# A change to a kernel

A Trainium2 kernel in Tile. Each change is traced through the code before it is run; then its result is given, and at the end why.

## The inputs

From the reference program:

~~~python
kernel_name = 'mk_gnn_resnorm_d1_gnn_r8_3df9fb'
_drawn_inputs = setup_inputs
def setup_inputs(seed: int=0):
    np.random.seed(seed)
    _w = jnp.asarray
    def _rec_inputs():
        import jax
        import jax.numpy as jnp
        _gk = jax.random.key(seed)
        x = -0.0006008 + 1.001 * jax.random.normal(jax.random.fold_in(_gk, 1), (6250, 128), jnp.float32)
        src = jax.random.randint(jax.random.fold_in(_gk, 2), (100000,), 0, 6250, jnp.int32)
        dst = jax.random.randint(jax.random.fold_in(_gk, 3), (100000,), 0, 6250, jnp.int32)
        _o = jnp.argsort(dst, stable=True)
        src = src[_o]
        dst = dst[_o]
        edge_attr_128 = 0.000167468 + 1.0002 * jax.random.normal(jax.random.fold_in(_gk, 11), (100000, 128), jnp.float32)
        return (x, src, dst, edge_attr_128)
    x, src, dst, edge_attr_128 = _rec_inputs()
    def _L0_gnn_setup():
        import jax, jax.numpy as jnp
        import numpy as np
        N_NODES = 2500
        N_EDGES = 40000
        D = 128
        LN_EPS = 1e-05
        key = jax.random.key(seed)
        k1, k2, k3, k4 = jax.random.split(key, 4)
        x = jax.random.normal(k1, (N_NODES, D), dtype=jnp.float32)
        edge_index = jax.random.randint(k2, (2, N_EDGES), 0, N_NODES, dtype=jnp.int64)
        edge_attr = jax.random.normal(k3, (N_EDGES, D), dtype=jnp.float32)
        W = jax.random.normal(k4, (3 * D, D), dtype=jnp.float32) / np.sqrt(3 * D)
        b = jnp.zeros((D,), dtype=jnp.float32)
        gamma = jnp.ones((D,), dtype=jnp.float32)
        beta = jnp.zeros((D,), dtype=jnp.float32)
        return {'x': x, 'edge_index': edge_index, 'edge_attr': edge_attr, 'W': W, 'b': b, 'gamma': gamma, 'beta': beta}
    _L0_gnn_all = _L0_gnn_setup()
    _L0_gnn_in = {k: v for k, v in _L0_gnn_all.items() if k in ('W', 'b', 'gamma', 'beta')}
    del _L0_gnn_all
    return {'x': x, 'src': src, 'dst': dst, 'edge_attr_128': edge_attr_128, 'L0_gnn_W': _L0_gnn_in['W'], 'L0_gnn_b': _L0_gnn_in['b'], 'L0_gnn_gamma': _L0_gnn_in['gamma'], 'L0_gnn_beta': _L0_gnn_in['beta']}
def setup_inputs(seed=0):
    import zlib
    import numpy as np
    out = dict(_drawn_inputs(seed))
    spreads = {'L0_gnn_b': (0.0, 0.1), 'L0_gnn_gamma': (1.0, 0.2), 'L0_gnn_beta': (0.0, 0.1)}
    factors = {}
    for name, (base, spread) in spreads.items():
        noise = np.random.default_rng([zlib.crc32(name.encode()), seed]).standard_normal(out[name].shape)
        drawn = base * np.exp(spread * noise) if base else spread * noise
        out[name] = jnp.asarray(drawn.astype(out[name].dtype))
    for name, factor in factors.items():
        out[name] = (out[name] * factor).astype(out[name].dtype)
    return out
~~~

## The kernel

This version passes the check below. Parts that the changes do not touch are left out, as marked.

~~~python
from contextlib import ExitStack
import concourse.bass as bass
import concourse.tile as tile
from concourse import mybir
from concourse._compat import with_exitstack
from concourse.masks import make_identity
F32 = mybir.dt.float32
BF16 = mybir.dt.bfloat16
F16 = mybir.dt.float16
I32 = mybir.dt.int32
AF = mybir.ActivationFunctionType
ALU = mybir.AluOpType
AX = mybir.AxisListType
P = 128
D = 128
LN_EPS = 1e-5
# ... lines 17 to 20 left out
NB, BN = 50, 125
RUN = 8
NPAD = 6400
PT = 4
# ... lines 25 to 30 left out
SPLITS = [(168, 4, 320, [12, 24, 44, 44, 44]),
# ... lines 32 to 39 left out
FN = 2
# ... lines 41 to 43 left out
XG = 4
ROW = 132
ACW = 130
MAGIC = 12582912.0
BIG = 1.0e4
def first_tiles():
    out = [0]
    for n, _, _, _ in SPLITS:
# ... lines 52 to 54 left out
def dram_ap(t, offset, ap):
    return bass.AP(tensor=t.tensor, offset=t.offset + offset, ap=ap)
# ... lines 57 to 60 left out
def flat(t):
    return t.rearrange("p t d -> p (t d)")
def fast_path(ctx, tc, io, bad_d):
    nc = tc.nc
    first_tile = first_tiles()
    const = ctx.enter_context(tc.tile_pool(name="const", bufs=1))
    dram = ctx.enter_context(tc.tile_pool(name="dram", bufs=1, space=bass.MemoryType.DRAM))
    psum = ctx.enter_context(tc.tile_pool(name="psum", bufs=1, space=bass.MemoryType.PSUM))
# ... lines 69 to 75 left out
    sorted_d = [dram.tile([NB * k * P + 2 * (n - k) * P, ROW], F32, name=f"sorted{s}")
                for s, (n, k, _, _) in enumerate(SPLITS)]
    tabs = ctx.enter_context(tc.tile_pool(name="tabs", bufs=1))
    place_pool = ctx.enter_context(tc.tile_pool(name="place", bufs=1))
    edge = ctx.enter_context(tc.tile_pool(name="edge", bufs=2))
    early = ExitStack()
    setup = early.enter_context(tc.tile_pool(name="setup", bufs=1))
    proj_pool = early.enter_context(tc.tile_pool(name="proj", bufs=2))
    xT_of = {}
    def load_x(g, k, queue=nc.sync):
        xT = proj_pool.tile([P, XG * P], F32, name="xT", bufs=3)
        n = min(XG * P, (NPAD, TABLES[2][1])[k] - g * XG * P)
        queue.dma_start(xT[:, :n], io[("xT", "xN")[k]][:, g * XG * P:g * XG * P + n])
        xT_of[g, k] = xT
# ... lines 90 to 95 left out
    w_in = io["W"].rearrange("(k p) d -> p k d", p=P)
    src_i = setup.tile([P, TILES], I32, name="src_i")
    dst_i = setup.tile([HALF, 2, PT * P], I32, name="dst_i")
    base_i = setup.tile([1, PIECES], I32, name="base_i")
    eps = const.tile([P, 1], F32, name="eps")
    nc.vector.memset(eps, LN_EPS)
# ... lines 102 to 105 left out
    nc.sync.dma_start(gamma_row, dram_ap(io["gamma"], 0, [[0, 1], [1, D]]))
    load_x(0, 1, nc.scalar)
    nc.sync.dma_start(src_i[:, :8 * n0], io["srcT"][:, :8 * n0])
    nc.scalar.dma_start(w3[:, 2, :], w_in[:, 2, :])
    nc.sync.dma_start(dst_i, io["dstC"])
    nc.scalar.dma_start(base_i, io["base"])
    warm = const.tile([P, 1], F32, name="warm")
    nc.scalar.activation(warm, eps, AF.Sqrt)
    order.close()
    def late_loads():
        nc.scalar.dma_start(w3[:, 0, :], w_in[:, 0, :])
        for t, v in ((b_bc, io["b"]), (beta_bc, io["beta"]), (gamma_bc, io["gamma"])):
            nc.scalar.dma_start(t, dram_ap(v, 0, [[0, P], [1, D]]))
    iota_i = const.tile([P, P], I32, name="iota_i")
    nc.gpsimd.iota(iota_i, pattern=[[1, P]], base=0, channel_multiplier=0)
    part_i = const.tile([P, 1], I32, name="part_i")
# ... lines 122 to 124 left out
    row_i = setup.tile([2, P], I32, name="row_i")
# ... lines 126 to 136 left out
    before = const.tile([P, P], BF16, name="before")
# ... lines 138 to 141 left out
    def constants():
# ... lines 143 to 146 left out
        nc.vector.tensor_scalar(before, iota_row, part, None, op0=ALU.is_gt)
        for i in range(2):
            nc.gpsimd.tensor_scalar(over_w[:, i:i + 1], part, (i + 1) * WN - 0.5, float(WN),
                                    op0=ALU.is_gt, op1=ALU.mult)
# ... lines 151 to 157 left out
    def clear(s, p0, n, queue):
        _, k, f, _ = SPLITS[s]
        parts = 2 * (k * P - f) // RUN
        return queue.dma_start(
            dram_ap(sorted_d[s], 2 * (p0 * k * P + f) * ROW,
                    [[RUN * ROW, parts], [2 * k * P * ROW, n], [1, RUN * ROW]]),
            row_bc(flat(empty[:parts, :, :]), n))
# ... lines 165 to 168 left out
    bias = const.tile([P, D], F32, name="bias")
    sgn_row = const.tile([1, D], F32, name="sgn_row")
    sgn_h = const.tile([1, D], BF16, name="sgn_h")
    def signs():
        nc.vector.tensor_scalar(sgn_row, gamma_row, 0.0, 2.0, op0=ALU.is_ge, op1=ALU.mult)
# ... lines 174 to 176 left out
        nc.scalar.copy(sgn, spread[:, 0, :])
        return spread[:, 0, :]
    def weights(j0, j1, signs=sgn):
        nc.vector.tensor_reduce(wsum[:, j0:j1], w3[:, j0:j1, :], axis=AX.X, op=ALU.add)
        nc.vector.tensor_scalar(wmean[:, j0:j1], wsum[:, j0:j1], 1.0 / D, None, op0=ALU.mult)
        for j in range(j0, j1):
            nc.vector.scalar_tensor_tensor(w[:, j, :], w3[:, j, :], wmean[:, j:j + 1], signs,
                                           op0=ALU.subtract, op1=ALU.mult)
    def edge_weights():
        nc.scalar.activation(w[:, 2, :], w3[:, 2, :], AF.Identity, accum_out=wsum[:, 2:3])
        nc.scalar.activation(wmean[:, 2:3], wsum[:, 2:3], AF.Identity, scale=-1.0 / D)
        nc.scalar.activation(w[:, 2, :], w3[:, 2, :], AF.Identity, bias=wmean[:, 2:3])
        nc.gpsimd.tensor_tensor(w[:, 2, :], w[:, 2, :], sgn, op=ALU.mult)
    def biases():
        nc.vector.tensor_reduce(wsum[:, 3:4], b_bc.unsqueeze(1), axis=AX.X, op=ALU.add)
        nc.vector.tensor_scalar(wmean[:, 3:4], wsum[:, 3:4], 1.0 / D, None, op0=ALU.mult)
        nc.vector.scalar_tensor_tensor(bias, b_bc, wmean[:, 3:4], sgn, op0=ALU.subtract,
                                       op1=ALU.mult)
# ... lines 195 to 201 left out
    def source_nodes(t0, t1):
        c = slice(t0, t1)
        nc.vector.tensor_copy(src_f[:, c], src_i[:, c])
        nc.vector.tensor_scalar(sloc[:, c], src_f[:, c], 0.5, 1.0 / NB, op0=ALU.add, op1=ALU.mult)
        nc.vector.tensor_scalar(sloc[:, c], sloc[:, c], -0.5, MAGIC, op0=ALU.add, op1=ALU.add)
        nc.vector.tensor_scalar(sloc[:, c], sloc[:, c], -MAGIC, None, op0=ALU.add)
        nc.vector.scalar_tensor_tensor(bkt[:, c], sloc[:, c], -float(NB), src_f[:, c],
                                       op0=ALU.mult, op1=ALU.add)
        nc.vector.tensor_copy(bkt_h[:, c], bkt[:, c])
    def source_pairs(t0, t1):
        c = slice(t0, t1)
        nc.vector.tensor_scalar(src_f[:, c], bkt[:, c], 0.5, -0.25, op0=ALU.mult, op1=ALU.add)
        nc.vector.tensor_scalar(src_f[:, c], src_f[:, c], MAGIC, None, op0=ALU.add)
        nc.vector.tensor_scalar(src_f[:, c], src_f[:, c], -MAGIC, None, op0=ALU.add)
        for s, (_, k, _, _) in enumerate(SPLITS):
            u0, u1 = max(t0, first_tile[s]), min(t1, first_tile[s + 1])
            if u0 < u1:
                nc.vector.scalar_tensor_tensor(bkt[:, u0:u1], src_f[:, u0:u1],
                                               2.0 * k * P - 2.0, bkt[:, u0:u1],
                                               op0=ALU.mult, op1=ALU.add)
# ... lines 222 to 231 left out
    def windows(k):
        if k == 0:
            nc.gpsimd.tensor_copy(first_f, dst_i[:, :, 0])
            nc.gpsimd.tensor_scalar(first_f, first_f, -1.0, None, op0=ALU.mult)
        else:
            nc.scalar.activation(drel[:, k - 1, :], dst_i[:, k - 1, :], AF.Identity,
                                 bias=first_f[:, k - 1:k])
    def keep_windows():
        nc.sync.dma_start(drel_d.rearrange("(p h) e -> p (h e)", h=2), flat(drel))
    def check_windows():
        nc.vector.tensor_copy(flat(dst_f), flat(dst_i))
# ... lines 243 to 255 left out
    base_c = const.tile([1, PIECES], I32, name="base_c")
    pieces_of = list(zip(TABLE_FROM, TABLE_FROM[1:]))
    def bases(k):
        if 0 in k:
            nc.vector.tensor_copy(base_f, base_i)
        for i in k:
            (q0, q1), (lo, hi) = pieces_of[i], TABLES[i]
            nc.vector.tensor_scalar(base_t[:, q0:q1], base_f[:, q0:q1], float(lo), float(hi - WN),
                                    op0=ALU.max, op1=ALU.min)
            nc.vector.tensor_scalar(base_c[:, q0:q1], base_t[:, q0:q1], -float(lo), None,
# ... lines 266 to 273 left out
    def project(g, k):
# ... lines 275 to 277 left out
        xT = xT_of[g, k % 2]
# ... lines 279 to 281 left out
        for j in range(m):
            nc.tensor.matmul(ps[:, j, :], xT[:, j * P:(j + 1) * P], w[:, min(k, 1), :],
# ... lines 284 to 286 left out
        if k == 0:
            o = [xa[:, t0:t0 + m, i * D:(i + 1) * D] for i in range(3)]
            nc.vector.tensor_tensor(full, full, row_bc(bias, m), op=ALU.add)
            yield
        else:
            xb_t = proj_pool.tile([P, 3, XG, D], BF16, name="xb", bufs=4)
            o = [xb_t[:, i, :m, :] for i in range(3)]
        nc.scalar.copy(o[0], full)
# ... lines 295 to 297 left out
        nc.scalar.copy(o[1], full)
# ... lines 299 to 301 left out
        if k == 1:
            n0 = g * XG * P
            for (lo, hi), t in zip(TABLES[:3], xb_d):
                if lo <= n0 < hi:
                    np = min(P, (hi - n0) // XG)
                    nc.sync.dma_start(
                        dram_ap(t, (n0 - lo) * D, [[XG * D, np], [(hi - lo) * D, 3], [1, XG * D]]),
# ... lines 309 to 311 left out
        if k == 2:
            nc.sync.dma_start(
                dram_ap(xb_d[3], t0 * D, [[NB * D, P], [NPAD * D, 3], [1, m * D]]),
# ... lines 315 to 317 left out
    place_i = const.tile([P, TILES], I32, name="place_i")
    for r in room:
        nc.vector.memset(r, -1.0)
    def places(s, t0, T):
# ... lines 322 to 328 left out
        parts = [(0, NB)] if early else [(0, NB // 2), (NB // 2, NB)]
        for b0, b1 in parts:
            nc.vector.tensor_tensor(oh_v[:, b0:b1, :], row_bc(bkt_h[:, t0:t0 + T], b1 - b0),
                                    col_bc(iota_p[:, b0:b1], T), op=ALU.is_equal)
            yield
        for b0, b1 in parts:
            nc.vector.tensor_tensor_scan(flat(sc_v[:, b0:b1, :]), flat(oh_v[:, b0:b1, :]),
                                         zero_p.to_broadcast([P, (b1 - b0) * T]),
                                         sc_v[:, b0 - 1, T - 1:T] if b0 else 0.0,
# ... lines 338 to 352 left out
        for b0, b1 in parts:
            nc.vector.tensor_tensor(far_v[:, b0:b1, :], oh_v[:, b0:b1, :],
                                    col_bc(at[:, b0:b1], T), op=ALU.mult)
# ... lines 356 to 358 left out
        for b0, b1 in zip(cuts, cuts[1:]):
            nc.vector.tensor_tensor(sc_v[:, b0:b1, :], sc_v[:, b0:b1, :], oh_v[:, b0:b1, :],
                                    op=ALU.mult)
# ... lines 362 to 364 left out
        sums = counts
        pg = PG if T > 12 else 13
        for k, (wt, v) in enumerate(((ident_f16, far_v), (ident_h, sc_v))):
            for b in range(0, NB, pg):
                g = min(pg, NB - b)
                nc.tensor.matmul(sums[:, :g * T], wt, flat(v[:, b:b + g, :]),
# ... lines 371 to 373 left out
        nc.vector.tensor_reduce(pos, sums[:, :pg * T].rearrange("p (g t) -> p t g", g=pg),
                                axis=AX.X, op=ALU.add)
        nc.vector.scalar_tensor_tensor(place_i[:, t0:t0 + T], pos, 2.0, bkt[:, t0:t0 + T],
                                       op0=ALU.mult, op1=ALU.add)
# ... lines 378 to 382 left out
    def check_room(s):
        for s, r in [(s, room[s])]:
            _, k, f, _ = SPLITS[s]
# ... lines 386 to 388 left out
            nc.vector.tensor_scalar(lo, n, float(f), None, op0=ALU.is_lt)
            nc.vector.scalar_tensor_tensor(lo, n, float(k * P), lo, op0=ALU.is_gt, op1=ALU.add)
# ... lines 391 to 398 left out
    HS, DG = 8, 2
# ... lines 400 to 403 left out
    def edge_loads(q):
# ... lines 405 to 408 left out
        eT = edge.tile([P, DG * PT * P], F32, name="eT", bufs=3)
        db = edge.tile([P, DG * PT * P], BF16, name="db", bufs=3)
        for n in ([(0, g)] if q else [(i, 1) for i in range(g)]):
            c0, c1 = n[0] * PT * P, min((n[0] + n[1]) * PT * P, (TILES - t0) * P)
            nc.sync.dma_start(eT[:, c0:c1], io["eT"][:, t0 * P + c0:t0 * P + c1])
# ... lines 414 to 416 left out
            nc.sync.dma_start(
                db[:, c0:c1], dram_ap(drel_d, t0 * P + c0, [[0, P], [1, c1 - c0]]))
        held[q // DG] = (eT, db)
# ... lines 420 to 436 left out
    def edge_spread(q):
# ... lines 438 to 442 left out
        nc.scalar.copy(near, db)
# ... lines 444 to 455 left out
    def features(q):
        m = min(PT, TILES - q * PT)
        c0 = q % DG * PT * P
        eT = held[q // DG][0][:, c0:c0 + m * P]
        hp = psum.tile([P, PT, P], F32, name="hp", bufs=2)
        for j in range(m):
            at = slice(j * P, (j + 1) * P)
            pe(nc.tensor.matmul(hp[:, j, :], eT[:, at], w[:, 2, :], start=j == 0, stop=False,
# ... lines 464 to 475 left out
    def evict(s, q):
# ... lines 477 to 479 left out
        if q > 0:
            nc.scalar.copy(hs[:, :m, 0:D], hp[:, :m, :])
        nc.scalar.copy(hs[:, :m, D], sloc[:, t0:t0 + m])
        if q == 0:
            nc.scalar.copy(hs[:, :m, 0:D], hp[:, :m, :])
# ... lines 485 to 488 left out
    def scatters(n, tied):
        total, seen, at = sum(c for _, c in done), 0, []
# ... lines 491 to 513 left out
    def open_late():
        early.close()
        late["blk"] = ctx.enter_context(tc.tile_pool(name="blk", bufs=2))
        late["fin"] = ctx.enter_context(tc.tile_pool(name="fin", bufs=2))
        late["msg"] = [late["blk"].tile([P, KMAX, ACW], F32, name=f"msg{i}", bufs=1)
                       for i in range(MS)]
        for m in late["msg"]:
            nc.vector.memset(m[:, :, D:ACW], 1.0)
        for _ in range(BANKS["sel"]):
            sel = psum.tile([P, PT, P], F32, name="sel", bufs=BANKS["sel"])
            nc.tensor.matmul(flat(sel), ones_h, row_bc(ones_h, PT), start=True, stop=True)
    KMAX = 2 * max(k for _, k, _, _ in SPLITS)
# ... lines 526 to 529 left out
    def cuts():
        t = beta2
        nc.vector.tensor_tensor(g2, gamma_bc, sgn, op=ALU.mult)
        nc.vector.tensor_scalar(t, g2, 1.0e-30, None, op0=ALU.max)
        nc.vector.reciprocal(t, t)
        nc.vector.tensor_tensor(t, t, beta_bc, op=ALU.mult)
        nc.vector.tensor_scalar(t, t, -1.0, BIG, op0=ALU.mult, op1=ALU.min)
        nc.vector.tensor_scalar(cut, t, -BIG, None, op0=ALU.max)
        nc.vector.tensor_scalar(t, t, BIG, None, op0=ALU.is_lt)
        nc.vector.tensor_tensor(g2, g2, t, op=ALU.mult)
        nc.vector.tensor_tensor(beta2, beta_bc, t, op=ALU.mult)
    loaded = {}
    def load_pair(s, p):
        k = 2 * SPLITS[s][1]
        pair = late["blk"].tile([P, KMAX, ROW], F32, name="hl", bufs=4)
        nc.sync.dma_start(flat(pair[:, :k, :]),
                          dram_ap(sorted_d[s], p * k * P * ROW, [[k * ROW, P], [1, k * ROW]]))
        loaded[s, p] = pair
    class Pair:
        def __init__(self, s, p):
            self.s, self.p, self.k = s, p, 2 * SPLITS[s][1]
            self.msg = late["msg"][(s * NB // 2 + p) % MS]
            m = -(-self.k // -(-self.k // PT))
            self.groups = [(j0, min(m, self.k - j0)) for j0 in range(0, self.k, m)]
            self.sel, self.std, self.rstd = {}, {}, {}
# ... lines 555 to 570 left out
        def turned(self):
            nc.scalar.copy(self.ohn[:, :self.k, :], self.tr[:, :self.k, :])
        def seed(self, g, copy=nc.scalar.copy, name="sel"):
            j0, m = self.groups[g]
            self.sel[g] = psum.tile([P, PT, P], F32, name=name, bufs=BANKS[name])
            copy(self.sel[g][:, :m, :], self.hl[:, j0:j0 + m, 0:D])
# ... lines 577 to 594 left out
        def square(self, g):
# ... lines 596 to 601 left out
            std = blk.tile([P, PT], F32, name="std", bufs=4)
            nc.scalar.activation(std[:, :m], ss[:, :m], AF.Sqrt, bias=eps, scale=1.0 / D)
            self.std[g] = std
        def root(self, g):
            m = self.groups[g][1]
            self.rstd[g] = late["blk"].tile([P, PT], F32, name="rstd", bufs=4)
            nc.vector.reciprocal(self.rstd[g][:, :m], self.std[g][:, :m])
        def scale(self, g):
            j0, m = self.groups[g]
            rstd = self.rstd[g]
            last = self.s == n_split - 1
            for j in sorted(range(m), key=lambda j: j % 2 if last else 0):
                nc.vector.scalar_tensor_tensor(self.msg[:, j0 + j, 0:D], self.sel[g][:, j, :],
                                               rstd[:, j:j + 1], cut, op0=ALU.mult, op1=ALU.max)
        def sums(self):
# ... lines 617 to 619 left out
            for h in range(2):
                for j in range(h, k, 2):
                    pe(nc.tensor.matmul(self.pa[:, h, :], self.ohe[:, j, :], self.msg[:, j, :],
# ... lines 623 to 639 left out
    class Finish:
        def __init__(self, b0, n):
            self.b0, self.n, self.total = b0, n, None
        def load(self):
            self.xs = late["fin"].tile([P, FN, D], F32, name="xs", bufs=5)
            nc.sync.dma_start(flat(self.xs), io["xblk"][:, self.b0 * D:(self.b0 + self.n) * D])
        def begin(self):
            b0, n = self.b0, self.n
            self.result()
            nc.gpsimd.tensor_tensor(self.y, acc[:, b0:b0 + n, 0:D], row_bc(g2, n), op=ALU.mult)
            nc.gpsimd.tensor_tensor(self.y, self.y, self.xs, op=ALU.add)
        def result(self):
            if self.b0 < NB - LAST_Y:
                self.y = late["fin"].tile([P, FN, D], F32, name="y", bufs=5)
                return
            if "last_y" not in late:
                late["last_y"] = late["fin"].tile([P, LAST_Y, D], F32, name="last_y", bufs=1)
            at = self.b0 - (NB - LAST_Y)
            self.y = late["last_y"][:, at:at + self.n, :]
        def counts(self, n):
            for j in range(self.n):
                nc.vector.scalar_tensor_tensor(self.y[:, j, :], beta_p, n[:, j, :],
                                               self.y[:, j, :], op0=ALU.mult, op1=ALU.add)
        def last_sums(self, j, pa, new):
            if j == 0:
                self.total = late["fin"].tile([P, FN], F32, name="total", bufs=4)
                self.part = late["fin"].tile([P, FN, D], F32, name="part", bufs=1)
            nc.vector.tensor_tensor(self.part[:, j, :], pa[:, j, 0:D], g2, op=ALU.mult)
            nc.vector.scalar_tensor_tensor(self.y[:, j, :], new[:, j, :], 1.0,
                                           self.part[:, j, :], op0=ALU.mult, op1=ALU.add,
                                           accum_out=self.total[:, j:j + 1])
        def stats_block(self, j):
            y = self.y
            if self.total is None:
                self.total = late["fin"].tile([P, FN], F32, name="total", bufs=4)
            nc.vector.scalar_tensor_tensor(y[:, j, :], beta_p, acc[:, self.b0 + j, D:D + 1],
                                           y[:, j, :], op0=ALU.mult, op1=ALU.add,
# ... lines 677 to 680 left out
        def squares(self, var):
            fsq = late["fin"].tile([P, FN, D], F32, name="fsq")
            for j in range(self.n):
                nc.scalar.activation(fsq[:, j, :], self.y[:, j, :], AF.Square, scale=-float(D),
                                     bias=self.total[:, j:j + 1], accum_out=var[:, j:j + 1])
        def root(self):
            fin = late["fin"]
            var = fin.tile([P, FN], F32, name="var")
            self.squares(var)
            self.std = fin.tile([P, FN], F32, name="fstd", bufs=3)
            nc.scalar.activation(self.std, var, AF.Sqrt, bias=eps, scale=1.0 / D ** 3)
        def norm(self):
            fin = late["fin"]
            self.rstd = fin.tile([P, FN], F32, name="frstd", bufs=3)
            nc.vector.reciprocal(self.rstd, self.std)
        def moved(self):
            fin = late["fin"]
            self.shift = fin.tile([P, FN], F32, name="shift", bufs=3)
            nc.vector.scalar_tensor_tensor(self.shift, self.total, -1.0 / D, self.rstd,
                                           op0=ALU.mult, op1=ALU.mult)
        def end_block(self, j, engine):
            y = self.y
            if engine is nc.scalar:
                nc.scalar.activation(y[:, j, :], y[:, j, :], AF.Identity,
                                     bias=self.shift[:, j:j + 1], scale=self.rstd[:, j:j + 1])
            else:
                engine.tensor_scalar(y[:, j, :], y[:, j, :], self.rstd[:, j:j + 1],
                                     self.shift[:, j:j + 1], op0=ALU.mult, op1=ALU.add)
        def end(self, engine, queue):
            for j in range(self.n):
                self.end_block(j, engine)
            queue.dma_start(io["out"][:, self.b0 * D:(self.b0 + self.n) * D], flat(self.y))
    n_split = len(SPLITS)
    def run(g, n=1):
        for _ in range(n):
# ... lines 716 to 729 left out
    def turning(n):
        for _ in range(n):
            nc.tensor.matmul(flat(tr), ones_h, row_bc(ones_h, PT), start=True, stop=True)
# ... lines 733 to 776 left out
    others = {0: lambda: (late_loads(), load_x(0, 0), nc.sync.dma_start(
                  src_i[:, 8 * n0:], io["srcT"][:, 8 * n0:])), 1: lambda: bases(range(2, len(TABLES))),
# ... lines 779 to 810 left out
    FLOW = [(14, lambda x: x.add()), (11, second(lambda x: (x.root(1), x.scale(1)))),
            (9, lambda x: (x.root(0), x.scale(0))), (13, lambda x: x.sums()),
# ... lines 813 to 821 left out
    def work(n):
        nonlocal n_steps
        for _ in range(n):
# ... lines 825 to 853 left out
    for s, (n_tiles, _, _, _) in enumerate(SPLITS):
        p0, p1 = first_tile[s] // PT, -(-first_tile[s + 1] // PT)
        slots = p1 - p0
        for i in range(slots):
# ... lines 858 to 871 left out
            work(min(n, 1))
# ... lines 873 to 885 left out
            work(n - 1)
# ... lines 887 to 910 left out
    def roots(i):
        ss = squares_of(i)
        sq = late["blk"].tile([P, PT, P], F32, name="sq")
        for j in range(PT):
            nc.scalar.activation(sq[:, j, :], x[i].sel[0][:, j, :], AF.Square, scale=float(D),
                                 accum_out=ss[:, j:j + 1])
        c = PT + FN if at(i - 4) else PT
        std = late["blk"].tile([P, PT + FN], F32, name="std6", bufs=4)
        nc.scalar.activation(std[:, :c], ss[:, :c], AF.Sqrt, bias=eps, scale=1.0 / D ** 3)
        x[i].std[0] = std
    def head():
# ... lines 922 to 924 left out
        work(1)
# ... lines 926 to 935 left out
        work(4)
        x[3].ones()
    both = {name: late["fin"].tile([P, 2 * FN], F32, name=name + "4", bufs=1)
            for name in ("total", "var", "std", "rstd", "shift")}
    for j, g in enumerate((f[n - 4], f[n - 3])):
        g.total = both["total"][:, j * FN:(j + 1) * FN]
    def tail(i):
        x[i].pick(0)
        if i == 3:
            x[1].sums()
# ... lines 946 to 957 left out
        if i > 1:
            x[i - 1 if i > 2 else 0].sums()
# ... lines 960 to 966 left out
        elif at(i - 3):
            f[i - 3].squares(both["var"][:, 0:FN])
# ... lines 969 to 979 left out
        rstd = late["blk"].tile([P, PT + FN], F32, name="rstd6", bufs=4)
        nc.vector.reciprocal(rstd[:, :c], x[i].std[0][:, :c])
        x[i].rstd[0] = rstd
        if at(i - 4):
            f[i - 4].rstd = rstd[:, PT:]
# ... lines 985 to 1001 left out
    n_last = 4 * len(pairs) + LEAD + 14
    work(max(4 * len(pairs) - n_steps, 2))
    while waiting:
        scatters(1, True)
        work(2)
    for p in range(4):
        load_pair(s, p)
    spare_bank = []
    def warm(n, behind=False):
        if not spare_bank:
            spare_bank.append(psum.tile([P, PT, P], F32, name="tr", bufs=BANKS["tr"]))
        for i in range(n):
            w = nc.tensor.matmul(flat(spare_bank[0]), ones_h, row_bc(ones_h, PT), start=True,
                                 stop=True)
            if behind and i == 0:
                tc.add_manual_dep(w.ins, last_scatter[0], written, reason="keeps PE at work")
    nc.vector.tensor_copy(beta_p, beta2)
    while n_steps < n_last - 5:
        work(1)
        warm(1)
    warm(4, True)
    order.enter_context(tc.manual_schedule(engines={mybir.EngineType.Pool}))
    flag = nc.values_load(bad_d[0:1, 0:1], min_val=0, max_val=1 << 20,
                          skip_runtime_bounds_check_because="a sum of small counts")
    head()
    assert not steps_at and not others and all(cleared[s] == NB // 2 for s in cleared)
    for i in range(n):
        tail(i)
    new = x[n - 1].betas(f[n - 1].y)
    x[n - 1].sums()
    f[n - 3].squares(both["var"][:, FN:])
    nc.scalar.activation(both["std"], both["var"], AF.Sqrt, bias=eps, scale=1.0 / D ** 3)
    f[n - 2].stats()
    nc.vector.reciprocal(both["rstd"], both["std"])
    nc.vector.scalar_tensor_tensor(both["shift"], both["total"], -1.0 / D, both["rstd"],
                                   op0=ALU.mult, op1=ALU.mult)
    for j, g in enumerate((f[n - 4], f[n - 3])):
        g.rstd, g.shift = (both[v][:, j * FN:(j + 1) * FN] for v in ("rstd", "shift"))
    f[n - 4].end(nc.gpsimd, nc.sync)
    for j in range(FN):
        f[n - 3].end_block(j, nc.gpsimd)
    f[n - 2].root()
    for j in range(FN):
        f[n - 1].last_sums(j, x[n - 1].pa, new)
    f[n - 1].root()
    f[n - 2].norm()
    f[n - 2].moved()
    f[n - 2].end_block(0, nc.vector)
    f[n - 2].end_block(1, nc.scalar)
    f[n - 1].norm()
    f[n - 1].moved()
    f[n - 1].end_block(1, nc.scalar)
    f[n - 1].end_block(0, nc.vector)
    nc.scalar.dma_start(io["out"][:, (NB - LAST_Y) * D:], flat(late["last_y"]))
    order.close()
    return flag
@with_exitstack
def gnn_resnorm_kernel(ctx, tc, io):
    nc = tc.nc
    keep = ctx.enter_context(tc.tile_pool(name="keep", bufs=1))
    bad_t = keep.tile([1, 1], I32, name="bad_t")
    with ExitStack() as inner:
        flag = fast_path(inner, tc, io, bad_t)
    with tc.If(flag > 0):
        with ExitStack() as inner:
            general_path(inner, tc, io)
G_CHUNK = 16
G_GROUP = 4
G_NODES = 8
def general_path(ctx, tc, io):
    nc = tc.nc
    src, dst, ea = io["src"], io["dst"], io["ea"]
    n_rows = -(-(N + P) // P) * P
    zrows = n_rows // P
    const = ctx.enter_context(tc.tile_pool(name="g_const", bufs=1))
    dram = ctx.enter_context(tc.tile_pool(name="g_dram", bufs=1, space=bass.MemoryType.DRAM))
    psum = ctx.enter_context(tc.tile_pool(name="g_psum", bufs=2, space=bass.MemoryType.PSUM))
    xa_d = dram.tile([N, D], F32, name="g_xa_d")
    xb_d = dram.tile([N, D], F32, name="g_xb_d")
    tables = [dram.tile([n_rows, D], F32, name=f"g_acc{k}") for k in range(G_GROUP)]
    groups = [(b0, min(G_NODES, NB - b0)) for b0 in range(0, NB, G_NODES)]
# ... lines 1083 to 1102 stand in the diff
    nc.vector.tensor_scalar(before, kmm, 0.0, None, op0=ALU.is_ge)
    spare_i = const.tile([P, 1], I32, name="g_spare_i")
    nc.gpsimd.iota(spare_i, pattern=[[1, 1]], base=N, channel_multiplier=1)
    spare = const.tile([P, 1], F32, name="g_spare")
    nc.vector.tensor_copy(spare, spare_i)
    with tc.tile_pool(name="g_node", bufs=2) as node:
# ... lines 1109 to 1115 stand in the diff
            for j in range(n):
# ... lines 1117 to 1129 stand in the diff
        n = min(G_CHUNK, (E - e0) // P)
        parts = P if n else E - e0
        chunks.append((e0, parts, max(n, 1)))
        e0 += parts * max(n, 1)
    def rows_ap(t, row0, parts, per_part, row):
        return dram_ap(t, row0 * row, [[per_part * row, parts], [1, per_part * row]])
# ... lines 1136 to 1148 stand in the diff
            nc.vector.tensor_copy(sf[:parts, :n], si[:parts, :n])
            soff = load.tile([P, G_CHUNK], F32, name="g_soff")
            nc.vector.tensor_scalar(soff[:parts, :n], sf[:parts, :n], spare[:parts], None,
                                    op0=ALU.subtract)
            for j0 in range(0, n, G_GROUP):
                m = min(G_GROUP, n - j0)
                ga = work.tile([P, G_GROUP, D], F32, name="g_ga")
                gb = work.tile([P, G_GROUP, D], F32, name="g_gb")
                for t, tab, ix in ((ga, xa_d, si), (gb, xb_d, di)):
                    for j in range(m):
                        nc.gpsimd.indirect_dma_start(
                            out=t[:parts, j, :], out_offset=None, in_=tab[:, :],
                            in_offset=bass.IndirectOffsetOnAxis(
                                ap=ix[:parts, j0 + j:j0 + j + 1], axis=0),
                        )
                same = work.tile([P, G_GROUP, P], F32, name="g_same")
                count = work.tile([P, G_GROUP], F32, name="g_count")
                for j in range(m):
                    nc.vector.scalar_tensor_tensor(
                        same[:parts, j, :parts], srow_t[:, j0 + j, :],
                        sf[:parts, j0 + j:j0 + j + 1], before[:parts, :parts],
                        op0=ALU.is_equal, op1=ALU.mult, accum_out=count[:parts, j:j + 1],
                    )
                first = work.tile([P, G_GROUP], F32, name="g_first")
                nc.vector.scalar_tensor_tensor(
                    first[:parts, :m], count[:parts, :m], 1.5, soff[:parts, j0:j0 + m],
                    op0=ALU.is_le, op1=ALU.mult,
                )
                idx = work.tile([P, G_GROUP], I32, name="g_idx")
                nc.vector.tensor_scalar(idx[:parts, :m], first[:parts, :m], spare[:parts], None,
                                        op0=ALU.add)
                pt = psum.tile([P, G_GROUP, D], F32, name="g_pt")
                for j in range(m):
# ... lines 1182 to 1188 stand in the diff
                nc.tensor.matmul(ph[:parts, :m, :], ident[:parts, :parts], gb[:parts, :m, :],
                                 start=False, stop=False)
                for j in range(m):
                    nc.tensor.matmul(ph[:parts, j, :], eT[:, j, :parts], we,
                                     start=False, stop=(j == m - 1))
                st = work.tile([P, G_GROUP, 6], F32, name="g_st")
                mv = work.tile([P, G_GROUP, 2], F32, name="g_mv")
# ... lines 1196 to 1205 stand in the diff
                        z[:parts, j, :], ph[:parts, j, :], mv[:parts, j, 0:1], gamma_bc[:parts],
                        op0=ALU.subtract, op1=ALU.mult,
                    )
                    nc.vector.scalar_tensor_tensor(
                        z[:parts, j, :], z[:parts, j, :], rstd[:parts, j:j + 1], beta_bc[:parts],
# ... lines 1211 to 1223 stand in the diff
                        out_offset=bass.IndirectOffsetOnAxis(ap=idx[:parts, j:j + 1], axis=0),
                        in_=sums[:parts, j, :], in_offset=None, compute_op=ALU.add,
                    )
    with tc.tile_pool(name="g_fin", bufs=2) as fin:
        for b0, n in groups:
# ... lines 1229 to 1235 stand in the diff
                nc.vector.tensor_tensor(a0, a0, a, op=ALU.add)
            st = fin.tile([P, G_NODES, 6], F32, name="g_fst")
            mv = fin.tile([P, G_NODES, 2], F32, name="g_fmv")
# ... lines 1239 to 1253 stand in the diff
    from concourse.bass_utils import run_bass_kernel_spmd
    a = {k: np.asarray(v) for k, v in inputs.items()}
    x, src, dst, ea = a["x"], a["src"], a["dst"], a["edge_attr_128"]
    assert x.shape == (N, D) and ea.shape == (E, D)
    pad = TILES * P - E
    xp = np.zeros((P * NB, D), x.dtype)
    xp[:N] = x
    xblk = xp.reshape(P, NB * D)
    xT = xp.reshape(P, NB, D).transpose(2, 1, 0).reshape(D, NB * P)
    n_all = TABLES[2][1]
    xN = np.zeros((n_all, D), x.dtype)
    xN[:] = x[:n_all]
    xN = xN.reshape(n_all // (XG * P), P, XG, D).transpose(3, 0, 2, 1).reshape(D, n_all)
    srcT = np.pad(src, (0, pad)).reshape(TILES, P).T
    eT = np.pad(ea, ((0, pad), (0, 0))).T
    dstC = np.pad(dst, (0, PIECES * PT * P - E), mode="edge").reshape(PIECES, PT * P)
    arrays = {
        "x": x, "src": src, "dst": dst, "ea": ea, "W": a["L0_gnn_W"], "b": a["L0_gnn_b"],
        "gamma": a["L0_gnn_gamma"], "beta": a["L0_gnn_beta"], "xT": xT, "xN": xN,
        "xblk": xblk, "srcT": srcT, "eT": eT, "dstC": dstC.reshape(HALF, 2, PT * P),
        "base": dstC[:, 0].reshape(1, PIECES),
    }
    arrays = {f"in_{k}": np.ascontiguousarray(v) for k, v in arrays.items()}
    nc = bacc.Bacc("TRN2", target_bir_lowering=False, num_devices=1,
                   dynamic_dma_scratch_size=4096)
    io = {k[3:]: nc.dram_tensor(k, v.shape, mybir.dt.from_np(v.dtype), kind="ExternalInput").ap()
          for k, v in arrays.items()}
    io["out"] = nc.dram_tensor("out", (P, NB * D), F32, kind="ExternalOutput").ap()
    with tile.TileContext(nc) as tc:
        gnn_resnorm_kernel(tc, io)
    r = run_bass_kernel_spmd(nc, [arrays], core_ids=[0])
    return r.results[0]["out"].reshape(P * NB, D)[:N]
~~~

## The check

Each version is built for the chip and then run in the instruction-level simulator with its race detector on. The run must end, and the outputs must be finite and agree with the reference within bounds. A version can fail by a data race, a semaphore race, a deadlock, NaN or inf, wrong values, a read of memory that it has not written, or a refusal by the build. The simulator fills memory that was never written with NaN and refuses most reads of bytes that still belong to an earlier tile. Tile gives a tile its slot at its first write; tiles of one tag take their slots in the order in which the code first writes them, while other ready work may be reordered; a deadlock over slots is found when the kernel is built. The race detector takes semaphore waits and drains, with what follows from them, as order. Queue order serves between TensorE's matmuls and transposes, except in the row-tile case below; on another engine it does not order a compute instruction's write after an earlier compute instruction's read, whatever the distance. It also counts as data races, when nothing orders them, two engines on one PSUM bank and 32-partition quadrant, reads included; two matmuls from different row tiles of one tiling mode into one bank and quadrant; and two Pool instructions in which different Q7 cores both read or both write the same 16 partitions, the cores being counted from each operand's start partition. A wait on an engine's compute instruction covers its earlier compute instructions. Most reads of SBUF or PSUM bytes last written under another tensor's name are refused, padding included.

## Change 1, to the kernel above

~~~diff
--- before.py
+++ after.py
@@ -1083,20 +1083,18 @@
     def by_block(t, b0, n):
         return dram_ap(t, b0 * D, [[NB * D, BN], [D, n], [1, D]])
     x_sb = const.tile([P, NB, D], F32, name="g_x_sb")
-    nc.sync.dma_start(flat(x_sb), io["xblk"])
+    nc.gpsimd.dma_start(flat(x_sb), io["xblk"])
     ident = const.tile([P, P], F32, name="g_ident")
     make_identity(nc, ident)
     wn = const.tile([P, 2, D], F32, name="g_wn")
-    nc.scalar.dma_start(wn, io["W"][0:2 * D, :].rearrange("(k p) d -> p k d", p=P))
+    nc.gpsimd.dma_start(wn, io["W"][0:2 * D, :].rearrange("(k p) d -> p k d", p=P))
     we = const.tile([P, D], F32, name="g_we")
-    nc.scalar.dma_start(we, io["W"][2 * D:3 * D, :])
+    nc.gpsimd.dma_start(we, io["W"][2 * D:3 * D, :])
     b_bc = const.tile([P, D], F32, name="g_b_bc")
     gamma_bc = const.tile([P, D], F32, name="g_gamma_bc")
     beta_bc = const.tile([P, D], F32, name="g_beta_bc")
     for t, v in ((b_bc, io["b"]), (gamma_bc, io["gamma"]), (beta_bc, io["beta"])):
-        nc.scalar.dma_start(t, dram_ap(v, 0, [[0, P], [1, D]]))
-    eps = const.tile([P, 1], F32, name="g_eps")
-    nc.vector.memset(eps, LN_EPS)
+        nc.gpsimd.dma_start(t, dram_ap(v, 0, [[0, P], [1, D]]))
     kmm = const.tile([P, P], I32, name="g_kmm")
     nc.gpsimd.iota(kmm, pattern=[[-1, P]], base=0, channel_multiplier=1)
     before = const.tile([P, P], F32, name="g_before")
@@ -1109,7 +1107,7 @@
         zero = node.tile([P, zrows * D], F32, name="g_zero", bufs=1)
         nc.vector.memset(zero, 0.0)
         for t in tables:
-            nc.scalar.dma_start(t.rearrange("(p r) d -> p (r d)", p=P), zero)
+            nc.gpsimd.dma_start(t.rearrange("(p r) d -> p (r d)", p=P), zero)
         for b0, n in groups:
             xa = node.tile([P, G_NODES, D], F32, name="g_xa")
             xb = node.tile([P, G_NODES, D], F32, name="g_xb")
@@ -1117,13 +1115,13 @@
                 pt = psum.tile([P, G_GROUP, D], F32, name="g_pt")
                 nc.tensor.transpose(pt[:, 0, :BN], x_sb[:BN, b0 + j, :], ident[:BN, :BN])
                 xT = node.tile([P, D], F32, name="g_xT")
-                nc.scalar.copy(xT[:, :BN], pt[:, 0, :BN])
+                nc.vector.tensor_copy(xT[:, :BN], pt[:, 0, :BN])
                 ph = psum.tile([P, G_GROUP, D], F32, name="g_ph")
                 nc.tensor.matmul(ph[:BN, 0:2, :], xT[:, :BN], wn, start=True, stop=True)
                 nc.vector.tensor_tensor(xa[:BN, j, :], ph[:BN, 0, :], b_bc[:BN], op=ALU.add)
-                nc.scalar.copy(xb[:BN, j, :], ph[:BN, 1, :])
+                nc.vector.tensor_copy(xb[:BN, j, :], ph[:BN, 1, :])
             for t, o in ((xa, xa_d), (xb, xb_d)):
-                nc.sync.dma_start(by_block(o, b0, n), t[:BN, :n, :])
+                nc.gpsimd.dma_start(by_block(o, b0, n), t[:BN, :n, :])
     chunks = []
     e0 = 0
     while e0 < E:
@@ -1136,13 +1134,13 @@
     with tc.tile_pool(name="g_load", bufs=2) as load, tc.tile_pool(name="g_work", bufs=2) as work:
         for e0, parts, n in chunks:
             et = load.tile([P, G_CHUNK, D], F32, name="g_et")
-            nc.sync.dma_start(flat(et[:parts, :n, :]), rows_ap(ea, e0, parts, n, D))
+            nc.gpsimd.dma_start(flat(et[:parts, :n, :]), rows_ap(ea, e0, parts, n, D))
             si = load.tile([P, G_CHUNK], I32, name="g_si")
-            nc.sync.dma_start(si[:parts, :n], rows_ap(src, e0, parts, n, 1))
+            nc.gpsimd.dma_start(si[:parts, :n], rows_ap(src, e0, parts, n, 1))
             di = load.tile([P, G_CHUNK], I32, name="g_di")
-            nc.sync.dma_start(di[:parts, :n], rows_ap(dst, e0, parts, n, 1))
+            nc.gpsimd.dma_start(di[:parts, :n], rows_ap(dst, e0, parts, n, 1))
             srow = load.tile([P, P * G_CHUNK], I32, name="g_srow")
-            nc.sync.dma_start(srow[:parts, :parts * n],
+            nc.gpsimd.dma_start(srow[:parts, :parts * n],
                               dram_ap(src, e0, [[0, parts], [1, parts * n]]))
             srow_t = srow[:parts, :parts * n].rearrange("k (p j) -> k j p", j=n)
             sf = load.tile([P, G_CHUNK], F32, name="g_sf")
@@ -1182,7 +1180,7 @@
                     nc.tensor.transpose(pt[:, j, :parts], et[:parts, j0 + j, :],
                                         ident[:parts, :parts])
                 eT = work.tile([P, G_GROUP, P], F32, name="g_eT")
-                nc.scalar.copy(eT[:, :m, :parts], pt[:, :m, :parts])
+                nc.vector.tensor_copy(eT[:, :m, :parts], pt[:, :m, :parts])
                 ph = psum.tile([P, G_GROUP, D], F32, name="g_ph")
                 nc.tensor.matmul(ph[:parts, :m, :], ident[:parts, :parts], ga[:parts, :m, :],
                                  start=True, stop=False)
@@ -1196,10 +1194,9 @@
                 for j in range(m):
                     nc.vector.bn_stats(st[:parts, j, :], ph[:parts, j, :])
                     nc.vector.bn_aggr(mv[:parts, j, :], st[:parts, j, :])
-                std = work.tile([P, G_GROUP], F32, name="g_std")
-                nc.scalar.activation(std[:parts, :m], mv[:parts, :m, 1], AF.Sqrt, bias=eps[:parts])
                 rstd = work.tile([P, G_GROUP], F32, name="g_rstd")
-                nc.vector.reciprocal(rstd[:parts, :m], std[:parts, :m])
+                nc.gpsimd.tensor_scalar(rstd[:parts, :m], mv[:parts, :m, 1], LN_EPS, -0.5,
+                                        op0=ALU.add, op1=ALU.pow)
                 z = work.tile([P, G_GROUP, D], F32, name="g_z")
                 for j in range(m):
                     nc.vector.scalar_tensor_tensor(
@@ -1211,13 +1208,13 @@
                         op0=ALU.mult, op1=ALU.add,
                     )
                 msg = work.tile([P, G_GROUP, D], F32, name="g_msg")
-                nc.scalar.activation(msg[:parts, :m, :], z[:parts, :m, :], AF.Relu)
+                nc.vector.tensor_scalar(msg[:parts, :m, :], z[:parts, :m, :], 0.0, None, op0=ALU.max)
                 pm = psum.tile([P, G_GROUP, D], F32, name="g_pm")
                 for j in range(m):
                     nc.tensor.matmul(pm[:parts, j, :], same[:parts, j, :parts], msg[:parts, j, :],
                                      start=True, stop=True)
                 sums = work.tile([P, G_GROUP, D], F32, name="g_sums")
-                nc.scalar.copy(sums[:parts, :m, :], pm[:parts, :m, :])
+                nc.vector.tensor_copy(sums[:parts, :m, :], pm[:parts, :m, :])
                 for j in range(m):
                     nc.gpsimd.indirect_dma_start(
                         out=tables[j][:, :],
@@ -1229,7 +1226,7 @@
             accs = []
             for k, t in enumerate(tables):
                 a = fin.tile([P, G_NODES, D], F32, name=f"g_a{k}")
-                (nc.sync, nc.scalar)[k % 2].dma_start(a[:BN, :n, :], by_block(t, b0, n))
+                nc.gpsimd.dma_start(a[:BN, :n, :], by_block(t, b0, n))
                 accs.append(a[:BN, :n, :])
             a0 = accs[0]
             for a in accs[1:] + [x_sb[:BN, b0:b0 + n, :]]:
@@ -1239,15 +1236,14 @@
             for j in range(n):
                 nc.vector.bn_stats(st[:BN, j, :], a0[:, j, :])
                 nc.vector.bn_aggr(mv[:BN, j, :], st[:BN, j, :])
-            std = fin.tile([P, G_NODES], F32, name="g_fstd")
-            nc.scalar.activation(std[:BN, :n], mv[:BN, :n, 1], AF.Sqrt, bias=eps[:BN])
             rstd = fin.tile([P, G_NODES], F32, name="g_frstd")
-            nc.vector.reciprocal(rstd[:BN, :n], std[:BN, :n])
+            nc.gpsimd.tensor_scalar(rstd[:BN, :n], mv[:BN, :n, 1], LN_EPS, -0.5,
+                                    op0=ALU.add, op1=ALU.pow)
             y = fin.tile([P, G_NODES, D], F32, name="g_y")
             for j in range(n):
                 nc.vector.tensor_scalar(y[:BN, j, :], a0[:, j, :], mv[:BN, j, 0:1],
                                         rstd[:BN, j:j + 1], op0=ALU.subtract, op1=ALU.mult)
-            nc.sync.dma_start(io["out"][:BN, b0 * D:(b0 + n) * D], flat(y[:BN, :n, :]))
+            nc.gpsimd.dma_start(io["out"][:BN, b0 * D:(b0 + n) * D], flat(y[:BN, :n, :]))
 def kernel(**inputs):
     import numpy as np
     import concourse.bacc as bacc
~~~

### Trace

**Step 1. The hunks in order.**
- Hunk 1: the `g_x_sb`, `g_wn`, `g_we` and three broadcast loads move from `nc.sync`/`nc.scalar` to `nc.gpsimd`. `g_eps` and its memset go.
- Hunk 2: the clearing DMA of four `g_acc{k}` tables moves to `nc.gpsimd`.
- Hunk 3: copies `g_pt` -> `g_xT` and `g_ph` -> `g_xb` move from ScalarE to VectorE. The stores to `g_xa_d` and `g_xb_d` move to `nc.gpsimd`.
- Hunk 4: loads of `g_et`, `g_si`, `g_di`, `g_srow` move to `nc.gpsimd`.
- Hunk 5: the `g_eT` evacuation moves to VectorE.
- Hunk 6: `g_std`, its Sqrt and the reciprocal go. `g_rstd` comes from a Pool `tensor_scalar` with `add` then `pow`.
- Hunk 7: Relu becomes a VectorE max with 0, and the `g_sums` copy moves to VectorE.
- Hunks 8 and 9: the table loads and the output store move to `nc.gpsimd`. `g_fstd` goes and `g_frstd` comes from Pool.

**Step 2. Does this code run?** The whole diff lies in `general_path`, called under `with tc.If(flag > 0):`. `flag` is loaded from `bad_d`, described as "a sum of small counts". The inputs are unchanged, `dst` is sorted, and `fast_path` is untouched, so the flag is as before. Lines that fill `bad_d` are left out, so both branch outcomes have to be followed. The build sees every instruction either way.

**Step 3. Do removed names still have readers?** `eps` in `general_path` was read by `bias=eps[:parts]` and `bias=eps[:BN]`, and both lines are deleted. `std` was read only by the two `reciprocal` lines, also deleted. The `eps` of `fast_path` is a separate local. The diff together with the printed stretches covers the body of `general_path` down to `kernel`, and neither name is left there. No reader is orphaned.

**Step 4. Are the moved DMAs legal on the Pool queue?** The Trainium skill's DMA page says Pool DMAs are SWDGE, and only a plain transpose is barred there. Dtypes match on both sides: `g_si`, `g_di`, `g_srow` are I32 from `src`/`dst`, and the rest are F32. No transfer touches PSUM: sources and destinations are SBUF tiles or DRAM.

Partition comes from dim 0 in each SBUF operand: `wn` is `[128, 2, 128]`, with `(k p) d -> p k d` on the DRAM side, and `t[:BN, :n, :]` is `[125, 8, 128]` against `[[NB * D, BN], [D, n], [1, D]]`. The last group has b0 = 48, n = 2, and columns 48*128 to 50*128 = 6400 lie within the row.

**Step 5. Does the small descriptor scratch overflow?** The build passes `dynamic_dma_scratch_size=4096`, and the hang page names too many descriptors for the carveout on Pool as a cause of hangs. Counts per DMA:
- `g_x_sb`: 128 rows of 25,600 contiguous bytes.
- `zero`: n_rows = 6400, zrows = 50, so 128 rows of 25,600 bytes.
- `g_wn`: 128 * 2 = 256 runs of 512 bytes, about 16 for each of 16 engines.
- `by_block`: n*D is contiguous, so 125 runs of up to 4,096 bytes.
- `g_et`: 128 runs of 8,192 bytes. `g_srow`: 128 runs of 8,192 bytes from a repeated source, which is allowed for a source.
- `g_si`: 128 runs of 64 bytes.

If a long run is cut into pieces, 25,600 bytes gives 7 pieces of 4 KiB at most, 896 in all, 56 per engine. At 16 bytes each, 4,096 bytes would hold 256 descriptors if it is counted per ring. How the builder counts that scratch is not printed. The kernel already puts indirect DMAs of up to 128 descriptors on this queue. No count here stands out.

**Step 6. Is order lost by putting everything on one queue?** The DMA page warns that one queue does not order two DMAs. Stores to `xa_d`/`xb_d` are followed by gathers `in_=tab[:, :]` on the same queue, and the clears by accumulating scatters into `tables[j][:, :]`. These are tiles of a Tile pool, so Tile records the write-then-read and emits a completion wait. It tracks DMA processors as separate clocks, so sharing the engine does not remove the dependency. The final table loads come after the scatters by the same tracking. The accumulating scatters of one table in consecutive groups also remain tracked write after write, and their lines are unchanged.

**Step 7. Is Pool `pow` sound?** Operands: `mv[:parts, :m, 1]`, SBUF, shape [128, 4] with step 2 elements = 8 bytes; `rstd[:parts, :m]`, SBUF; immediates `LN_EPS`, -0.5. No PSUM operand, so the Pool prohibition is not met. Result: (var + 1e-5)^-0.5, equal to 1/sqrt(var + eps). Variance is nonnegative, so the base is at least about 1e-5 and no NaN arises. For the final group n = 2, columns 0:2 only are written and read. Both `mv` and `rstd` start at partition 0, so each Q7 core reads and writes its own 16 partitions. Whether the builder admits `pow` on Pool the Trainium skill does not say; this stays the open point.

**Step 8. Are cross-engine edges covered for rstd?** `bn_aggr` on VectorE writes `mv`, Pool reads it, Pool writes `rstd`, and VectorE reads `rstd[:parts, j:j + 1]`. All are tiles, and Tile emits the semaphores. `g_rstd` has two slots; a new write waits on the release by the VectorE readers two groups earlier. Pool issues group i+1's gathers without needing group i's `msg`, so no cycle appears.

**Step 9. PSUM evacuations.** `g_xT` copies `pt[:, 0, :BN]`, 125 columns on 128 partitions, all written by the transpose. `g_xb` copies `ph[:BN, 1, :]`, written by the matmul over `0:2`. `g_eT` and `g_sums` copy `:m`, written for all j < m. The final chunk: 100000 = 781*128 + 32; 48 chunks of 16, one of 13, then parts = 32, n = 1, with slices `:32, :1`. Every read lies inside what was written. VectorE replaces ScalarE, each instruction having one PSUM input. Reading `ph` on VectorE beside `xa`'s add is same-engine, so one fewer pair of engines shares a bank.

**Step 10. Relu and space.** `max(z, 0.0)` equals Relu. Removed tiles shrink SBUF use; nothing is added.

**Step 11. The If and the output.** ScalarE and SyncE lose their work inside the branch. Output stores in `fast_path` come from `nc.sync`/`nc.scalar`, the one in the branch from Pool; both write `io["out"]`, and the overlap remains an access that Tile tracks. `order.close()` ends Pool's manual schedule before `return flag`, so it does not reach the branch.

**Step 12. Weighing.** No certain fault was found. The riskiest new access is Pool's `tensor_scalar` into `rstd`, closed for data by `bn_aggr` writing `mv[:parts, j, :]` for all j first; what remains is a refusal of `pow` on Pool or of a DMA over the scratch at build. The forecast is that the version passes.

Verdict before the run: it passes the check (chance of passing: 87 in 100).

### Result

The version was refused by the build.

~~~text
AssertionError: tensor_scalar on nc.gpsimd: op0=add and op1=pow must each be one of bypass, add, subtract, mult, max, min, is_equal, is_gt, is_ge, is_le, is_lt, the Pool engine's TENSOR_SCALAR op set (neuron-cc: NCC_IXCG966 "Instruction engine check failed (Pool)"; a bit-vector op pair is a Vector-engine-only form there, NCC_IBIR766). not_equal and the bit-vector ops run on nc.vector.tensor_scalar; divide, pow, mod and abs_max on neither engine's tensor_scalar
  line 1279, in kernel: gnn_resnorm_kernel(tc, io)
  line 1067, in gnn_resnorm_kernel: general_path(inner, tc, io)
  line 1198, in general_path: nc.gpsimd.tensor_scalar(rstd[:parts, :m], mv[:parts, :m, 1], LN_EPS, -0.5,
~~~

## Trying a fix

The message refuses `op1=pow` in a `tensor_scalar` on `nc.gpsimd`; `op0=add` is in the listed set. Line 1198 is the `g_rstd` call that hunk 6 put in place of the Sqrt and reciprocal. Step 7 left open whether `pow` is admitted there. The build stops at this first call, so the same pair writing `g_frstd` would be refused next. The message bars `pow` from both engines' `tensor_scalar`, so moving the call to VectorE is no cure. A repair has to supply 1/sqrt(var + LN_EPS) at both places from admitted operations. The kernel's former form, a ScalarE Sqrt with `bias=eps` followed by VectorE's `reciprocal`, does that and needs the `g_eps` tile again. Every moved DMA, copy and Relu stays moved.

~~~diff
--- before.py
+++ after.py
@@ -1096,4 +1096,6 @@
     for t, v in ((b_bc, io["b"]), (gamma_bc, io["gamma"]), (beta_bc, io["beta"])):
         nc.gpsimd.dma_start(t, dram_ap(v, 0, [[0, P], [1, D]]))
+    eps = const.tile([P, 1], F32, name="g_eps")
+    nc.vector.memset(eps, LN_EPS)
     kmm = const.tile([P, P], I32, name="g_kmm")
     nc.gpsimd.iota(kmm, pattern=[[-1, P]], base=0, channel_multiplier=1)
@@ -1195,7 +1197,8 @@
                     nc.vector.bn_stats(st[:parts, j, :], ph[:parts, j, :])
                     nc.vector.bn_aggr(mv[:parts, j, :], st[:parts, j, :])
+                std = work.tile([P, G_GROUP], F32, name="g_std")
+                nc.scalar.activation(std[:parts, :m], mv[:parts, :m, 1], AF.Sqrt, bias=eps[:parts])
                 rstd = work.tile([P, G_GROUP], F32, name="g_rstd")
-                nc.gpsimd.tensor_scalar(rstd[:parts, :m], mv[:parts, :m, 1], LN_EPS, -0.5,
-                                        op0=ALU.add, op1=ALU.pow)
+                nc.vector.reciprocal(rstd[:parts, :m], std[:parts, :m])
                 z = work.tile([P, G_GROUP, D], F32, name="g_z")
                 for j in range(m):
@@ -1237,7 +1240,8 @@
                 nc.vector.bn_stats(st[:BN, j, :], a0[:, j, :])
                 nc.vector.bn_aggr(mv[:BN, j, :], st[:BN, j, :])
+            std = fin.tile([P, G_NODES], F32, name="g_fstd")
+            nc.scalar.activation(std[:BN, :n], mv[:BN, :n, 1], AF.Sqrt, bias=eps[:BN])
             rstd = fin.tile([P, G_NODES], F32, name="g_frstd")
-            nc.gpsimd.tensor_scalar(rstd[:BN, :n], mv[:BN, :n, 1], LN_EPS, -0.5,
-                                    op0=ALU.add, op1=ALU.pow)
+            nc.vector.reciprocal(rstd[:BN, :n], std[:BN, :n])
             y = fin.tile([P, G_NODES, D], F32, name="g_y")
             for j in range(n):
~~~

Both `pow` calls are gone, and the restored instructions and tiles `g_eps`, `g_std` and `g_fstd` stood in the passing kernel, so neither legality nor space is new. Tile orders `mv`, `std` and `rstd` across the engines. What remains is a fault hidden behind the refusal: the loads and stores moved to the Pool queue meet `dynamic_dma_scratch_size=4096`, and the counts of step 5 stay modest. A pass is likely. Chance of passing: 87 in 100.

The patched version passed the check.

The run confirms that the build accepts the version without `pow` and that it passes the check, though it was not run on a chip. The patch cures the fault at both sites. It gives up part of the change: ScalarE keeps one Sqrt per edge group and per node group in `general_path`, with `g_eps`. The moved DMAs and copies were tested only together, so no hunk is proven alone. The lines that fill `bad_d` are left out, so the printed text does not show whether the simulator entered the branch; if `flag` was 0, these instructions were built but not executed.

## Why change 1 failed

The deciding rule comes from the message: both ops of a Pool `tensor_scalar` have to lie in that engine's op set. One op outside it refuses the instruction, whatever its values. Before the change these lines took the root with a ScalarE activation and inverted it with `nc.vector.reciprocal`. The runtime value of `flag` gave no shelter, since the body of `tc.If` is emitted either way.

On a chip. The build refuses this version, so no program exists and nothing reaches a chip.

The trace in hindsight. Step 7 showed that the operands lie in SBUF and that the base is positive, then left open whether the builder admits `pow` on Pool. Step 12 weighed that open point as a small remainder and forecast a pass.

The printed code gave evidence against it. The Pool `tensor_scalar` calls shown use simple ops such as `is_gt`, `mult` and `add`, and `pow` stands in no printed line but the two added ones. The inverse roots of the kernel before the change go through a `Sqrt` activation and `nc.vector.reciprocal`, although that takes two engines. An op with no printed precedent on that engine deserved much more weight than a share of 13 in 100.

The scratch worry of step 5 brought no refusal by the build and no failure in the check: the patched version keeps all the Pool DMAs. That is evidence about their execution only if the branch was taken.

To carry over. When a change puts an arithmetic op on an engine's `tensor_scalar` for the first time, check both ops against that engine's allowed set before checking the values. `pow` is refused there on Pool and on VectorE alike, even inside a branch that may never be taken.
